# A change to a kernel

A Trainium2 kernel in Tile. Each change is traced through the code before it is run; then its result is given, and at the end why.

## The inputs

From the reference program:

~~~python
kernel_name = 'mk_adj_resnorm_d2_adj_256_068f74'
~~~

The reference program's inputs, by name, type and shape:

~~~text
x: float32 [2708, 256]
adj: float32 [2708, 2708]
L0_gnn_W1: float32 [64, 256]
L0_gnn_W2: float32 [64, 64]
L0_gnn_W3: float32 [64, 256]
L0_gnn_U1: float32 [2, 256, 256]
L0_gnn_U2: float32 [2, 256, 256]
L0_gnn_ln_g: float32 [256]
L0_gnn_ln_b: float32 [256]
L1_gnn_W: float32 [4, 256, 64]
L1_gnn_a: float32 [4, 128, 1]
~~~

## The kernel

This version passes the check below. Parts that the changes do not touch are left out, as marked.

~~~python
from contextlib import ExitStack
import concourse.bass as bass
import concourse.tile as tile
from concourse import mybir
from concourse.masks import make_identity
from concourse._compat import with_exitstack
F32 = mybir.dt.float32
BF16 = mybir.dt.bfloat16
I32 = mybir.dt.int32
AF = mybir.ActivationFunctionType
ALU = mybir.AluOpType
AX = mybir.AxisListType
PSUM = bass.MemoryType.PSUM
P = 128
# ... lines 15 to 17 left out
CHUNK = 512
CHUNKS_0, SORTED_0 = 16, 56
CHUNKS_1, SORTED_1 = 28, 48
SEGS = 7
GUESS = (-15.51493, 1.904322, -0.01908268)
# ... lines 23 to 31 stand in the diff
    ctx: ExitStack,
    tc: tile.TileContext,
    x: bass.AP,
    adj: bass.AP,
    adjT: bass.AP,
    w1T: bass.AP,
    w2T: bass.AP,
    w3T: bass.AP,
    u1T: bass.AP,
    u2T: bass.AP,
    ln_g: bass.AP,
    ln_b: bass.AP,
    gat_w: bass.AP,
    gat_a: bass.AP,
    out: bass.AP,
):
    nc = tc.nc
    N, D = x.shape
    DA = w1T.shape[1]
    STEPS = u1T.shape[0]
    H, _, FO = gat_w.shape
    DC = D // P
    NT = (N + P - 1) // P
    rows = [P] * 16 + [110] * 6
    assert sum(rows) == N and len(rows) == NT
# ... lines 57 to 62 stand in the diff
            groups[-1].append(t)
        else:
            groups.append([t])
    assert STEPS == 2 and DC == 2 and DA == 64 and H * FO == D
    const = ctx.enter_context(tc.tile_pool(name="const", bufs=1))
    small = ctx.enter_context(tc.tile_pool(name="small", bufs=4))
    def by_tile(dst, src, nt0=0, nt1=NT):
        t = nt0
        while t < nt1:
            u = t
            while u < nt1 and rows[u] == rows[t]:
                u += 1
            nc.sync.dma_start(
                dst[: rows[t], t - nt0 : u - nt0, :],
                src[off[t] : off[u]].rearrange("(t p) d -> p t d", p=rows[t]),
# ... lines 78 to 87 left out
    kept = ctx.enter_context(tc.tile_pool(name="kept", bufs=1, space=bass.MemoryType.DRAM))
# ... lines 89 to 97 left out
        for t0 in range(0, NT, step):
# ... lines 99 to 115 left out
        nc.scalar.activation(dst, src, AF.Copy, accum_out=sq)
        nc.gpsimd.tensor_scalar(nm, sq, -1.0 / D, None, op0=ALU.mult)
        yield
        nc.scalar.activation(dst, src, AF.Square, bias=nm, accum_out=sq)
# ... lines 120 to 123 left out
        nc.scalar.activation(dst, src, AF.Identity, scale=rs, bias=nb)
    def sources(t, pool, room, queue=nc.sync):
# ... lines 126 to 129 left out
        xT = pool.tile([P, DC, P], F32, name="xT")
# ... lines 131 to 158 left out
    GT = 8
    spans = [list(range(g, min(g + GT, NT))) for g in range(0, NT, GT)]
    GW = GT * rows[0]
# ... lines 162 to 166 left out
    line = const.tile([GT * H, P], F32, name="line")
    def share(g, tr):
# ... lines 169 to 174 left out
        nc.scalar.activation(line[:k, :m], tr[:k, 0, :m], AF.Exp, scale=1.0 - NEG_SLOPE)
# ... lines 176 to 183 left out
                    lines[2 * k + h].partition_broadcast(P),
                )
    first = list(range(GT, NT - LATE)) + list(range(GT)) + list(range(NT - LATE, NT))
# ... lines 187 to 193 stand in the diff
        nc.scalar.activation(bar, bar, AF.Square)
        if j in spans[g]:
            own = bar[:, off[j] - i0 : off[j + 1] - i0]
            nc.vector.tensor_tensor(own, own, ident[:k, :k], op=ALU.max)
# ... lines 198 to 204 stand in the diff
        grp = groups[n]
        tr = ps.tile([P, 4, P], F32, name="tr")
        for q, t in enumerate(grp):
            nc.tensor.transpose(
                tr[: rows[t], q, :m], e[:m, off[t] : off[t + 1]], ident[:m, :m]
            )
        eT = pool.tile([P, 4, P], F32, name="eT")
        k = rows[grp[0]]
        copy(eT[:k, : len(grp), :m], tr[:k, : len(grp), :m])
        return eT
    def weigh(acc, ahead, m, value, turn_next, between=None):
        for n, grp in enumerate(groups):
            eT, ahead = ahead, turn_next(n + 1)
            for q, t in enumerate(grp):
                nc.tensor.matmul(
                    acc, eT[: rows[t], q, :m], value(t),
                    start=(t == 0), stop=(t == NT - 1),
                )
            if between:
                between(n)
        return ahead
# ... lines 226 to 231 stand in the diff
            w2_sb = w0.tile([P, DA], F32, name="w2_sb")
            u_sb = w0.tile([P, STEPS, 2, DC, D], F32, name="u_sb")
            load_x(xe)
            nc.scalar.dma_start(w1_sb, w1T.rearrange("(c p) e -> p c e", p=P))
            nc.scalar.dma_start(w3_sb, w3T.rearrange("(c p) e -> p c e", p=P))
            for s in range(STEPS):
                nc.scalar.dma_start(w2_sb[s * DA : (s + 1) * DA, :], w2T)
            for s in range(STEPS):
                for k, u in enumerate((u1T, u2T)):
                    nc.scalar.dma_start(u_sb[:, s, k], u[s].rearrange("(c p) e -> p c e", p=P))
            NB = 24
            halves = w0.tile([P, NB], F32, name="halves")
            for k in range(NB):
                nc.gpsimd.memset(halves[:, k : k + 1], 2.0 ** (-k))
            keep = l0.enter_context(tc.tile_pool(name="keep", bufs=1))
            ep = l0.enter_context(tc.tile_pool(name="ep", bufs=2))
            wk = l0.enter_context(tc.tile_pool(name="wk", bufs=1))
            tpp = l0.enter_context(tc.tile_pool(name="tpp", bufs=4))
            adjp = l0.enter_context(tc.tile_pool(name="adjp", bufs=2))
            ps_lg = l0.enter_context(tc.tile_pool(name="ps_lg", bufs=2, space=PSUM))
            ps_tr = l0.enter_context(tc.tile_pool(name="ps_tr", bufs=2, space=PSUM))
            ps_ac = l0.enter_context(tc.tile_pool(name="ps_ac", bufs=2, space=PSUM))
# ... lines 254 to 259 left out
            def project(s, t, src):
                m = rows[t]
                lo, hi = s * DA, (s + 1) * DA
# ... lines 263 to 265 left out
                xT = rowp.tile([P, DC, P], F32, name="xT")
                nc.scalar.copy(xT[:, :, :m], tp[:, :, :m])
                pj = ps_sm.tile([P, 3, P], F32, name="sm")
                for n, w in enumerate((w1_sb, w3_sb)):
                    for c in range(DC):
                        nc.tensor.matmul(
                            pj[lo:hi, n, :m], w[:, c, :], xT[:, c, :m],
                            start=(c == 0), stop=(c == DC - 1),
                        )
                h1 = rowp.tile([P, P], F32, name="h1")
                nc.scalar.copy(h1[lo:hi, :m], pj[lo:hi, 0, :m])
                nc.scalar.copy(kT[lo:hi, off[t] : off[t + 1]], pj[lo:hi, 1, :m])
                nc.tensor.matmul(
                    pj[lo:hi, 2, :m], w2_sb[lo:hi, :], h1[lo:hi, :m], start=True, stop=True
                )
                nc.scalar.copy(qT[lo:hi, off[t] : off[t + 1]], pj[lo:hi, 2, :m])
            def scores(s, t):
                m = rows[t]
                lo, hi = s * DA, (s + 1) * DA
                e = ep.tile([P, N], F32, name="e")
                for c0, w in chunks:
                    lg = ps_lg.tile([P, CHUNK], F32, name="lg")
                    nc.tensor.matmul(
                        lg[:m, :w], qT[lo:hi, off[t] : off[t + 1]], kT[lo:hi, c0 : c0 + w],
# ... lines 290 to 307 stand in the diff
                    nc.vector.scalar_tensor_tensor(
                        scr[:m], e[:m], cand[:m], e[:m],
                        op0=ALU.is_ge, op1=ALU.mult, accum_out=mass[:m],
                    )
                jumps = [8, 4, 2, 1]
                for k, j in enumerate(jumps):
                    evaluate()
                    nxt = jumps[k + 1] if k + 1 < len(jumps) else 0
                    up, down = 2.0 ** nxt, 2.0 ** (nxt - j)
                    nc.vector.tensor_scalar(
                        hit[:m], mass[:m], tau[:m], up - down, op0=ALU.is_ge, op1=ALU.mult
                    )
# ... lines 320 to 326 stand in the diff
                    evaluate()
                    low = min(k + 1, NB - 1)
                    nc.vector.scalar_tensor_tensor(
                        hit[:m], mass[:m], tau[:m], bits[:m, k : k + 1],
                        op0=ALU.is_ge, op1=ALU.mult,
                    )
                    nc.vector.scalar_tensor_tensor(
                        cand[:m], hit[:m], bits[:m, low : low + 1], cand[:m],
                        op0=ALU.subtract, op1=ALU.add,
                    )
                theta = cand
                nc.vector.scalar_tensor_tensor(
                    e[:m], e[:m], theta[:m], e[:m],
# ... lines 340 to 359 stand in the diff
                count = wk.tile([P, N], F32, name="scr")
                nc.vector.tensor_tensor_scan(
                    count[:m], same[:m], same[:m], 0.0, op0=ALU.add, op1=ALU.max
                )
                nc.vector.scalar_tensor_tensor(
                    same[:m], count[:m], need[:m], same[:m], op0=ALU.is_ge, op1=ALU.mult
                )
                nc.vector.scalar_tensor_tensor(
# ... lines 368 to 374 stand in the diff
                m = rows[t]
                ac = ps_ac.tile([P, CHUNK], F32, name="ac")
                def turn_next(n):
                    return turned(e, m, n, tpp, ps_tr, nc.scalar.copy) if n < len(groups) else None
                weigh(ac[:m, :D], turn_next(0), m, lambda j: cur[: rows[j], j, 0:D], turn_next)
                nc.scalar.activation(dst, ac[:m, :D], AF.Copy, scale=rden[:m])
            def walk(s, t, dst):
                m = rows[t]
                blk = adjp.tile([P, NT, P], F32, name="blk")
                by_tile(blk[:, :, :m], adjT[:, off[t] : off[t + 1]])
                cur, w = (xe, D + 1) if s == 0 else (xf1, D)
                ac = ps_ac.tile([P, CHUNK], F32, name="ac")
                for j in range(NT):
                    nc.tensor.matmul(
                        ac[:m, :w], blk[: rows[j], j, :m], cur[: rows[j], j, 0:w],
                        start=(j == 0), stop=(j == NT - 1),
# ... lines 391 to 397 stand in the diff
                nc.vector.tensor_add(own[:m], ac[:m, :D], cur[:m, t, 0:D])
                nc.vector.tensor_scalar(dst, own[:m], r, None, op0=ALU.mult)
            def finish(t, xf2, xa2):
                m = rows[t]
                terms = (xf1[:m, t, :], xa1[:m, t, :], xf2[:m], xa2[:m])
                yT = rowp.tile([P, STEPS * 2 * DC, P], F32, name="yT")
                for n in range(STEPS):
# ... lines 405 to 411 left out
                    nc.scalar.copy(yT[:, 2 * DC * n : 2 * DC * (n + 1), :m], tp[:, :, :m])
                zp = ps_ac.tile([P, CHUNK], F32, name="ac")
                us = u_sb.rearrange("p s k c e -> p (s k c) e")
                for n in range(STEPS * 2 * DC):
# ... lines 416 to 429 left out
            for s in range(STEPS):
                cur = xe if s == 0 else xa1
                ahead = scores(s, 0)
                for t in range(NT):
                    m = rows[t]
                    e, tau = ahead
                    if t + 1 < NT:
                        ahead = scores(s, t + 1)
                    if s == 0:
                        xf, xa = xf1[:, t, :], xa1[:, t, :]
                    else:
                        xf = rowp.tile([P, D], F32, name="xf2")
                        xa = rowp.tile([P, D], F32, name="xa2")
                    walk(s, t, xf[:m])
                    rden = top_p(t, e, tau)
                    attend(t, e, rden, cur, xa[:m])
                    if s == 0:
                        project(1, t, xa)
                    else:
                        finish(t, xf, xa)
            for t in range(NT):
                for _ in sources(t, rowp, lambda: ps_tr.tile([P, 4, P], F32, name="tr")):
# ... lines 452 to 461 stand in the diff
        ps_lg, ps_wk, ps_at, ps_tr = (
            l0.enter_context(tc.tile_pool(name=name, bufs=bufs, space=PSUM))
            for name, bufs in (("ps_lg", 2), ("ps_wk", 1), ("ps_at", 1), ("ps_tr", 2))
        )
        HN = N // 2
        pieces = [(c, min(CHUNK, HN - c)) for c in range(0, HN, CHUNK)]
# ... lines 468 to 474 stand in the diff
        w2_sb = tmp[:DA, P : P + DA]
        w1_sb = heldp.tile([P, D], F32, name="xa1")[:DA].rearrange("p (c d) -> p c d", c=DC)
# ... lines 477 to 479 left out
            nc.scalar.dma_start(wkqk[:, :, 2 * h, :], w3T.rearrange("(c p) e -> p c e", p=P))
        xm = keep.tile([P, NT, D], F32, name="xm")
# ... lines 482 to 488 stand in the diff
            c = pool.tile([P, width], F32, name=name)
            nc.gpsimd.memset(c, value)
# ... lines 491 to 493 left out
        minus1 = constant("minus1", -1.0)
        power = constant("power", -STEP[4])
        ones = constant("ones", 1.0, 1, const)
        place = w0.tile([P, 8], F32, name="place")
        for k in range(8):
            nc.gpsimd.memset(place[:, k : k + 1], float(k))
        facts = [
            [
                constant(f"fact{s}{k}", v, NT, const)
                for k, v in enumerate((1.0, 1.0, 0.0, float(sorted_[s]), 0.0))
            ]
            for s in range(STEPS)
# ... lines 506 to 510 left out
        ba = keepb.tile([P, NT, D], F32, name="ba")
        qT = keep.tile([P, N], F32, name="qT")
        dram = l0.enter_context(tc.tile_pool(name="dram", bufs=1, space=bass.MemoryType.DRAM))
# ... lines 514 to 519 stand in the diff
            tr = ps_tr.tile([P, 4, P], F32, name="tr")
            for c in range(DC):
                nc.tensor.transpose(tr[:DA, c, :], w1_raw[:, c, :], ident)
            nc.vector.tensor_copy(w1_sb, tr[:DA, 0:DC, :])
            for c in range(DC):
                tr = ps_tr.tile([P, 4, P], F32, name="tr")
# ... lines 526 to 529 left out
        def project(s, c0, w, pj, xT, copy_q, copy_k):
            for lo, hi, h in ((c0, min(c0 + w, HN), 0), (max(c0, HN), c0 + w, 1)):
                if lo >= hi:
                    continue
                here, there = slice(h * DA, (h + 1) * DA), slice((1 - h) * DA, (2 - h) * DA)
                at = slice(lo - c0, hi - c0)
                for c in range(DC):
                    nc.tensor.matmul(
                        pj[:, at], wkqk[:, c, h : h + 2].rearrange("p h e -> p (h e)"),
                        xT[:, c, at], start=(c == 0), stop=(c == DC - 1),
                    )
                copy_k(kT[s][here, lo - h * HN : hi - h * HN], pj[here, at])
                copy_q(qT[there, lo:hi], pj[there, at])
                nc.gpsimd.dma_start(qT[here, lo:hi], qT[there, lo:hi])
        def turn(src, m, tp, copy, xT=None):
            if xT is None:
                xT = rowp.tile([P, DC, P], F32, name="xT")
            for c in range(DC):
                nc.tensor.transpose(
                    tp[:, c, :m], src[:m, c * P : (c + 1) * P], ident[:m, :m]
                )
            copy(xT[:, :, :m], tp[:, 0:DC, :m])
            return xT
# ... lines 553 to 560 stand in the diff
                for h in range(2):
                    part = slice(h * DA, (h + 1) * DA)
                    nc.tensor.matmul(
# ... lines 564 to 566 left out
                nc.scalar.activation(
                    halves[:m, :, c0 : c0 + w], lg[:m, :, :w], AF.Exp,
                    accum_out=zp[:m, n : n + 1],
# ... lines 570 to 575 left out
            tau = new("tau", m)
            nc.gpsimd.tensor_scalar(tau, z, TOP_P, None, op0=ALU.mult)
            return e, z, tau
        def new(name, m):
            return small.tile([P, 1], F32, name=name)[:m]
        def tally(t, e, rth, func, name):
            m = rows[t]
# ... lines 583 to 589 stand in the diff
            m = rows[t]
            y, slope, rth = (new(k, m) for k in ("y", "slope", "rth"))
            nc.gpsimd.tensor_copy(y, z.bitcast(I32))
# ... lines 593 to 599 left out
            nc.scalar.activation(rth, slope, AF.Exp, scale=y, bias=nguess0[:m])
            sign = tally(t, e, rth, AF.Sign, "sign")
            pos, kept, g, rth1 = (new(k, m) for k in ("pos", "kept", "g", "rth1"))
            nc.gpsimd.tensor_scalar(pos, sign, 0.5, N / 2 + 0.5, op0=ALU.mult, op1=ALU.add)
            nc.gpsimd.tensor_tensor(pos, pos, minus1[:m], op=ALU.pow)
            nc.gpsimd.tensor_mul(kept, tau, rth)
            yield
            over = tally(t, e, rth, AF.Relu, "over")
# ... lines 608 to 620 left out
        def bound(t, e, z, tau, rth, sign, over):
            m = rows[t]
            inv, kept, g, hi, huge = (new(k, m) for k in ("inv", "kept", "g", "hi", "huge"))
            nc.vector.tensor_scalar(
                inv, sign, 0.5, N / 2 + 0.5, op0=ALU.mult, op1=ALU.add
            )
            nc.vector.reciprocal(inv, inv)
            nc.vector.scalar_tensor_tensor(
                kept, tau, rth, over, op0=ALU.mult, op1=ALU.subtract
# ... lines 630 to 632 left out
            nc.vector.tensor_scalar(g, g, JUMP[2], None, op0=ALU.max)
            nc.vector.reciprocal(hi, rth)
            nc.vector.scalar_tensor_tensor(hi, hi, g, g, op0=ALU.mult, op1=ALU.mult)
# ... lines 636 to 648 stand in the diff
            cand = sortp.tile([P, CHUNKS_1, 8], F32, name="cand")[:m, : parts[s]]
            for n in range(parts[s]):
                if n == parts[s] // 2:
                    yield
                nc.vector.max(cand[:, n, :], src[:m, n * size : min(N, (n + 1) * size)])
            return cand
        def settle(s, t, e, cand, tau):
            m = rows[t]
            want = sorted_[s]
            _, nxt, most, above, left = (f[:m, t : t + 1] for f in facts[s])
            nc.vector.tensor_reduce(most, cand[:, :, 7], axis=AX.X, op=ALU.max)
            flat = cand.rearrange("p n k -> p (n k)")
            work = sortp.tile([P, CHUNKS_1 * 8], F32, name="work")[:m, : parts[s] * 8]
            top = sortp.tile([P, SORTED_0], F32, name="top")[:m, :want]
# ... lines 663 to 666 left out
            sums = sortp.tile([P, SORTED_0], F32, name="sums")[:m, :want]
            nc.vector.tensor_tensor_scan(sums, top, top, 0.0, op0=ALU.add, op1=ALU.max)
            nc.vector.scalar_tensor_tensor(
                sums, sums, tau, top, op0=ALU.subtract, op1=ALU.is_ge, accum_out=left
            )
            nc.vector.tensor_tensor_reduce(
                sums, sums, top, 1.0, 0.0, op0=ALU.mult, op1=ALU.max, accum_out=nxt
            )
            nc.vector.tensor_scalar(
                sums, top, nxt, None, op0=ALU.is_gt, op1=ALU.add, accum_out=above
            )
            key = e
            if s:
                yield
                need = new("need", m)
                upto = small.tile([P, SEGS], F32, name="upto")[:m]
                nc.vector.tensor_add(need, above, left)
                nc.vector.tensor_scalar(
                    need, need, -1.0, float(want), op0=ALU.mult, op1=ALU.add
                )
                nc.vector.tensor_scalar(work, flat, nxt, None, op0=ALU.is_equal)
# ... lines 688 to 695 left out
                nc.vector.tensor_scalar(wants[:m, t], upto, need, None, op0=ALU.add)
                few = sortp.tile([P, SEGS, 8], F32, name="few")[:m]
                none = sortp.tile([P, SEGS, 8], F32, name="none")[:m]
                nc.vector.tensor_tensor(
                    few, place[:m].unsqueeze(1).to_broadcast([m, SEGS, 8]),
                    wants[:m, t].unsqueeze(2).to_broadcast([m, SEGS, 8]), op=ALU.is_lt,
                )
                nc.vector.tensor_scalar(none, few, -1.0, None, op0=ALU.add)
                nc.vector.scalar_tensor_tensor(
# ... lines 705 to 720 stand in the diff
            if s:
                seen = yield from survey(t, e, z, tau)
                src, rest = bound(t, e, z, tau, *seen)
            else:
                src, rest = e, tau
# ... lines 726 to 741 stand in the diff
            blocks = [load(*queue[0]), load(*queue[1])]
            yield
            for n, (s, t, j0, j1) in enumerate(queue):
                m = rows[t]
                cur, w = (xe, D + 1) if s == 0 else (xm, D)
                while s and unfinished:
                    yield True
                blk = blocks.pop(0)
                if n + 2 < len(queue):
                    blocks.append(load(*queue[n + 2]))
                if j0 == 0:
                    ac = ps_wk.tile([P, CHUNK], F32, name="walk")
# ... lines 754 to 756 left out
                    else:
                        ca = finp.tile([P, D], F32, name="ca", bufs=4)
                    if s:
                        cb = finp.tile([P, D], F32, name="cb")
                        nc.sync.dma_start(ca[:m], x[off[t] : off[t + 1], :])
# ... lines 762 to 777 left out
        def after_walk0(t, ac, ca):
# ... lines 779 to 781 left out
            xf = rowp.tile([P, D + 1], F32, name="xf")
# ... lines 783 to 786 left out
            nc.gpsimd.tensor_add(xm[:m, t, :], xf[:m, :D], ca[:m])
            unfinished.remove(t)
        pair = []
        def after_attention0(t, xa):
            m = rows[t]
            yield
            if t % 2 == 0:
                pair[:] = [rowp.tile([P, DC, 2 * P], F32, name="xT2", bufs=1)]
            both = pair[0]
            xT = both[:, :, m * (t % 2) : m * (t % 2 + 1)]
            tp = ps_tr.tile([P, 4, P], F32, name="tr")
            turn(xa, m, tp, nc.scalar.copy, xT)
            yield
            if t % 2:
                pj = ps_tr.tile([P, 4, P], F32, name="tr").rearrange("p a b -> p (a b)")
                project(1, off[t - 1], 2 * m, pj, both, nc.scalar.copy, nc.scalar.copy)
                yield
            terms2(t, xT)
        def terms1(t, xT):
            m = rows[t]
# ... lines 807 to 813 stand in the diff
            nc.scalar.copy(cs[:m], cy[:m, 0:D])
            nc.scalar.copy(xe[:m, t, 0:D], cy[:m, D : 2 * D])
            nc.gpsimd.dma_start(c1[t][:m], cs[:m])
        def terms2(t, xT):
            m = rows[t]
# ... lines 819 to 825 stand in the diff
            nc.scalar.copy(cs[:m], cy[:m, 0:D])
            nc.scalar.copy(ba[:m, t, :], cy[:m, D : 2 * D])
            nc.gpsimd.dma_start(c2[t][:m], cs[:m])
# ... lines 829 to 835 stand in the diff
            while t not in held:
                yield
            nc.gpsimd.tensor_add(xt, ca[:m], cb[:m])
            nc.gpsimd.tensor_add(xt, xt, xw)
            nc.gpsimd.tensor_add(xt, xt, held.pop(t)[:m])
            nc.gpsimd.tensor_add(ca[:m], ca[:m], b_sb[:m])
            if t < NT - LATE:
                yield
# ... lines 844 to 849 stand in the diff
        owed = [0]
        def advance(parts):
            for g in list(parts):
                if next(g, parts) is parts:
                    parts.remove(g)
        def slot(spend, begin=None):
            advance(going)
# ... lines 857 to 862 stand in the diff
                owed[0] -= 1
# ... lines 864 to 873 stand in the diff
                if s and t == NT - 2:
                    share(0, ps_tr.tile([P, 4, P], F32, name="tr"))
# ... lines 876 to 884 stand in the diff
                            nc.gpsimd.dma_start(c3[t][:m], xa[:m])
                            stored.add(t)
                        elif s:
                            held[t] = xa
                        else:
# ... lines 890 to 908 stand in the diff
            for c in range(DC):
                nc.sync.dma_start(
                    wg[:, c], gat_w[:, c * P : (c + 1) * P, :].rearrange("h p o -> p h o")
                )
            nc.sync.dma_start(
# ... lines 914 to 919 stand in the diff
                    lo = FO * (1 - k)
                    nc.vector.tensor_mul(pr, wg[:, c], ga[:, :, lo : lo + FO])
                    nc.vector.tensor_reduce(
                        wx[:, c, D + k * H : D + (k + 1) * H], pr, axis=AX.X, op=ALU.add
                    )
        x_turned = ba.rearrange("p t d -> p (t d)")[:, : DC * N].rearrange(
            "p (c n) -> p c n", c=DC
        )
        def turn_x(grp):
            k = rows[grp[0]]
            w, c0 = k * len(grp), off[grp[0]]
            tp = ps_lg.tile([P, 2, CHUNK], F32, name="lg")
            for c in range(DC):
                for q, t in enumerate(grp):
# ... lines 934 to 937 left out
            for c, copy in enumerate((nc.scalar.copy, nc.vector.tensor_copy)):
                copy(x_turned[:, c, c0 : c0 + w], tp[:, c, :w])
            return c0, w
        with tc.manual_schedule(engines=engines):
            query_weights()
            ahead = turn_x(groups[0])
            for n in range(len(groups)):
                c0, w = ahead
                if n + 1 < len(groups):
                    ahead = turn_x(groups[n + 1])
                pj = ps_tr.tile([P, 4, P], F32, name="tr").rearrange("p a b -> p (a b)")
                project(
                    0, c0, w, pj, x_turned[:, :, c0 : c0 + w],
                    nc.scalar.copy, nc.vector.tensor_copy,
                )
            ahead = []
            for n in range(10):
# ... lines 955 to 968 stand in the diff
            while doing:
                slot(NT)
        def verdict(room):
            good = small.tile([P, 2, NT], F32, name="good")
            for s, r in enumerate(sorted_):
                z, nxt, most, above, left = facts[s]
                ok, more = good[:, s, :], small.tile([P, NT], F32, name="more")
                nc.vector.tensor_tensor(ok, most, nxt, op=ALU.is_le)
                nc.vector.scalar_tensor_tensor(
                    ok, nxt, 0.0, ok, op0=ALU.is_gt, op1=ALU.mult
# ... lines 979 to 1023 left out
    def layer1(ep, adjp, r=None, verdict=None, early=()):
        l1 = ExitStack()
        pp, rp, pj, keep = (
            l1.enter_context(tc.tile_pool(name=name, bufs=bufs))
# ... lines 1028 to 1031 left out
        ps_v = l1.enter_context(tc.tile_pool(name="ps_v", bufs=1, space=PSUM))
# ... lines 1033 to 1037 left out
        def settle(g, t, val, den, u, last):
            m = rows[t]
            cols = slice(off[t] - off[spans[g][0]], off[t + 1] - off[spans[g][0]])
            for q in range(2):
                nc.tensor.transpose(u[:m, q, :], val[:, q, cols], ident)
            nc.tensor.transpose(u[:m, 2, :], den[:, cols], ident)
            rden = small.tile([P, H], F32, name="rden")
            nc.vector.reciprocal(
                rden[:m], u[:m, 2, :].rearrange("p (h o) -> p h o", h=H)[:, :, 0]
            )
            res = pp.tile([P, H, FO], F32, name="res", bufs=5)
            sums = u[:m, 0:2, :].rearrange("p q (h o) -> p (q h) o", h=2)
            if last and t % 2:
                nc.vector.tensor_tensor(
                    res[:m], sums, rden[:m].unsqueeze(2).to_broadcast([m, H, FO]), op=ALU.mult
                )
            else:
                for h in range(H):
                    nc.scalar.activation(
                        res[:m, h, :], sums[:, h, :], AF.Copy, scale=rden[:m, h : h + 1]
                    )
            yield
            flat = res[:m].rearrange("p h o -> p (h o)")
            nc.gpsimd.tensor_add(flat, flat, xe[:m, t, 0:D])
            yield
            o = pp.tile([P, D], F32, name="o")[:m]
            if last:
                st = small.tile([P, 6], F32, name="ln_st")[:m]
                mv = small.tile([P, 2], F32, name="ln_mv")[:m]
                ve, rs, nb = (small.tile([P, 1], F32, name=f"ln_{k}")[:m] for k in ("ve", "rs", "nb"))
                nc.vector.bn_stats(st, flat)
                nc.vector.bn_aggr(mv, st)
                nc.vector.tensor_scalar(ve, mv[:, 1:2], LN_EPS, None, op0=ALU.add)
                nc.gpsimd.tensor_tensor(rs, ve, minus_half[:m], op=ALU.pow)
                nc.gpsimd.tensor_scalar(nb, mv[:, 0:1], rs, -1.0, op0=ALU.mult, op1=ALU.mult)
                yield
                nc.scalar.activation(o, flat, AF.Identity, scale=rs, bias=nb)
                nc.sync.dma_start(out[off[t] : off[t + 1], :], o)
                return
            yield from layernorm_beside(o, flat, m)
            yield
            nc.scalar.dma_start(out[off[t] : off[t + 1], :], o)
# ... lines 1080 to 1091 left out
        targets, masks, probs, acc = {0: r}, {}, {}, {}
# ... lines 1093 to 1100 left out
        def weights(n):
            if n < len(order):
# ... lines 1103 to 1105 left out
                bar = masks.pop(n)
                for h, pt in enumerate(probs[n]):
                    nc.vector.scalar_tensor_tensor(
                        pt[:k, :gw], targets[g][h // 2][:k, h % 2, :gw], tj[:k, j, h : h + 1],
                        bar, op0=ALU.max, op1=ALU.mult,
# ... lines 1111 to 1160 left out
        rest, running = [], []
# ... lines 1162 to 1184 left out
        for n in range(0, len(order), 2):
# ... lines 1186 to 1189 left out
            if i == 0:
                acc = [
# ... lines 1192 to 1194 left out
            last = i + 2 == NT
            if last:
                val = pp.tile([P, 2, GW], F32, name="val", bufs=1)
                den = pp.tile([P, GW], F32, name="den", bufs=1)
            for u in (n, n + 1):
                for k in range(2):
                    values(u, (2 * k, 2 * k + 1))
                    if last and u > n:
                        for c, (c0, w) in enumerate(cuts[g]):
                            copy = nc.scalar.copy if c == 0 else nc.vector.tensor_copy
# ... lines 1205 to 1209 left out
            if last:
                for c, (c0, w) in enumerate(cuts[g]):
                    copy = nc.scalar.copy if c == 0 else nc.vector.tensor_copy
                    copy(den[:, c0 : c0 + w], acc[2][c][:, :w])
                assert not rest
                rest = [(g, t, val, den) for t in spans[g]]
# ... lines 1216 to 1218 left out
        homes = [ps_v.tile([P, CHUNK], F32, name=f"acc{k}_{c}") for k in range(2) for c in range(2)]
# ... lines 1220 to 1227 left out
    with ExitStack() as both:
        adjp = both.enter_context(tc.tile_pool(name="adjp", bufs=3))
        ep = both.enter_context(tc.tile_pool(name="ep", bufs=3))
# ... lines 1231 to 1234 left out
    with tc.If(flag > 0):
        general_layer0()
        with ExitStack() as again:
            adjp = again.enter_context(tc.tile_pool(name="adjp", bufs=3))
            ep = again.enter_context(tc.tile_pool(name="ep", bufs=3))
# ... lines 1240 to 1255 left out
def kernel(**inputs):
# ... lines 1257 to 1263 left out
    for name, source, order in _ARGS:
# ... lines 1265 to 1267 left out
        args.append(
            nc.dram_tensor(
# ... lines 1270 to 1274 left out
    args.append(nc.dram_tensor("out_0_dram", shape, dt, kind="ExternalOutput").ap())
# ... lines 1276 to 1279 left out
~~~

## The check

Each version is built for the chip and then run in the instruction-level simulator with its race detector on. The run must end, and the outputs must be finite and agree with the reference within bounds. A version can fail by a data race, a semaphore race, a deadlock, NaN or inf, wrong values, a read of memory that it has not written, or a refusal by the build. The simulator fills memory that was never written with NaN and refuses most reads of bytes that still belong to an earlier tile. Tile gives a tile its slot at its first write; tiles of one tag take their slots in the order in which the code first writes them, while other ready work may be reordered; a deadlock over slots is found when the kernel is built.

## Change 1, to the kernel above

~~~diff
--- before.py
+++ after.py
@@ -23,9 +23,11 @@
 STEP = (0.8376, 6.606, 0.9177, 3.68, 3.28)
 JUMP = (0.665, 13.0, 0.2)
 NARROW = 26.0
+START = (4, 2)
 SPEND_BETWEEN, SPEND_1 = 7, (7, 6, 7, 7, 6, 7)
 HELD, WAITING = 6, 4
 LN2 = 0.6931471805599453
+SIDE, SQ, FIRST = 32, 4, 6
 Z_LOW, Z_HIGH = 1e-25, 1e30
 @with_exitstack
 def kernel_body(
@@ -57,6 +59,7 @@
     off = [sum(rows[:t]) for t in range(NT + 1)]
     chunks = [(c, min(CHUNK, N - c)) for c in range(0, N, CHUNK)]
     HT = NT // 2
+    WIDE, MASKED = NT * P, N + P - min(rows)
     groups = []
     for t in range(NT):
         if groups and len(groups[-1]) < 4 and rows[groups[-1][0]] == rows[t]:
@@ -187,7 +190,7 @@
     def neighbours(g, j, adjp):
         k = rows[j]
         i0, i1 = off[spans[g][0]], off[spans[g][-1] + 1]
-        bar = adjp.tile([P, NT - HT, P], F32, name="blk")
+        bar = adjp.tile([P, GT, P], F32, name="blk")
         bar = bar.rearrange("p t d -> p (t d)")[:k, : i1 - i0]
         nc.sync.dma_start(bar, adjT[off[j] : off[j + 1], i0:i1])
         nc.scalar.activation(bar, bar, AF.Sign)
@@ -198,7 +201,7 @@
         return bar
     def room(pool):
         return [
-            pool.tile([P, N], F32, name="e")[:, : 2 * GW].rearrange("p (h i) -> p h i", h=2)
+            pool.tile([P, WIDE], F32, name="e")[:, : 2 * GW].rearrange("p (h i) -> p h i", h=2)
             for _ in range(2)
         ]
     def turned(e, m, n, pool, ps, copy):
@@ -226,6 +229,7 @@
     def general_layer0():
         with ExitStack() as l0:
             rowp = l0.enter_context(tc.tile_pool(name="rowp", bufs=2))
+            few = l0.enter_context(tc.tile_pool(name="few", bufs=4))
             w0 = l0.enter_context(tc.tile_pool(name="w0", bufs=1))
             w1_sb = w0.tile([P, DC, DA], F32, name="w1_sb")
             w3_sb = w0.tile([P, DC, DA], F32, name="w3_sb")
@@ -290,18 +294,18 @@
                         start=True, stop=True,
                     )
                     nc.scalar.copy(e[:m, c0 : c0 + w], lg[:m, :w])
-                nmx = small.tile([P, 1], F32, name="nmx")
+                nmx = few.tile([P, 1], F32, name="nmx")
                 nc.vector.tensor_reduce(nmx[:m], e[:m], axis=AX.X, op=ALU.max, negate=True)
-                z = small.tile([P, 1], F32, name="z")
+                z = few.tile([P, 1], F32, name="z")
                 nc.scalar.activation(e[:m], e[:m], AF.Exp, bias=nmx[:m], accum_out=z[:m])
-                tau = small.tile([P, 1], F32, name="tau")
+                tau = few.tile([P, 1], F32, name="tau")
                 nc.vector.tensor_scalar(tau[:m], z[:m], TOP_P, None, op0=ALU.mult)
                 return e, tau
             def top_p(t, e, tau):
                 m = rows[t]
-                cand = small.tile([P, 1], F32, name="cand")
-                mass = small.tile([P, 1], F32, name="mass")
-                hit = small.tile([P, 1], F32, name="hit")
+                cand = few.tile([P, 1], F32, name="cand")
+                mass = few.tile([P, 1], F32, name="mass")
+                hit = few.tile([P, 1], F32, name="hit")
                 nc.vector.memset(cand, 2.0 ** (-15 + 8))
                 def evaluate():
                     scr = wk.tile([P, N], F32, name="scr")
@@ -320,7 +324,7 @@
                     nc.vector.scalar_tensor_tensor(
                         cand[:m], hit[:m], down, cand[:m], op0=ALU.add, op1=ALU.mult
                     )
-                bits = small.tile([P, NB], F32, name="bits")
+                bits = few.tile([P, NB], F32, name="bits")
                 nc.vector.tensor_scalar(bits[:m], halves[:m], cand[:m], None, op0=ALU.mult)
                 nc.vector.tensor_add(cand[:m], cand[:m], bits[:m, 1:2])
                 for k in range(1, NB):
@@ -340,20 +344,20 @@
                     op0=ALU.is_ge, op1=ALU.mult, accum_out=mass[:m],
                 )
                 same = wk.tile([P, N], BF16, name="same")
-                n_same = small.tile([P, 1], F32, name="n_same")
+                n_same = few.tile([P, 1], F32, name="n_same")
                 nc.vector.tensor_scalar(
                     same[:m], e[:m], theta[:m], None,
                     op0=ALU.is_equal, op1=ALU.add, accum_out=n_same[:m],
                 )
-                ntheta = small.tile([P, 1], F32, name="ntheta")
+                ntheta = few.tile([P, 1], F32, name="ntheta")
                 nc.vector.tensor_scalar(ntheta[:m], theta[:m], -1.0, None, op0=ALU.mult)
-                rth = small.tile([P, 1], F32, name="rth")
+                rth = few.tile([P, 1], F32, name="rth")
                 nc.vector.reciprocal(rth[:m], theta[:m])
-                above = small.tile([P, 1], F32, name="above")
+                above = few.tile([P, 1], F32, name="above")
                 nc.vector.scalar_tensor_tensor(
                     above[:m], n_same[:m], ntheta[:m], mass[:m], op0=ALU.mult, op1=ALU.add
                 )
-                need = small.tile([P, 1], F32, name="need")
+                need = few.tile([P, 1], F32, name="need")
                 nc.vector.tensor_sub(need[:m], tau[:m], above[:m])
                 nc.vector.tensor_mul(need[:m], need[:m], rth[:m])
                 nc.vector.tensor_scalar(need[:m], need[:m], 0.5, 1.0, op0=ALU.max, op1=ALU.add)
@@ -368,7 +372,7 @@
                     e[:m], same[:m], ntheta[:m], e[:m],
                     op0=ALU.mult, op1=ALU.add, accum_out=mass[:m],
                 )
-                rden = small.tile([P, 1], F32, name="rden")
+                rden = few.tile([P, 1], F32, name="rden")
                 nc.vector.reciprocal(rden[:m], mass[:m])
                 return rden
             def attend(t, e, rden, cur, dst):
@@ -391,7 +395,7 @@
                     )
                 r = rinv[:m, t : t + 1]
                 if s == 0:
-                    rsum = small.tile([P, 1], F32, name="rsum")
+                    rsum = few.tile([P, 1], F32, name="rsum")
                     nc.vector.tensor_scalar(rsum[:m], ac[:m, D : D + 1], 1.0, None, op0=ALU.add)
                     nc.vector.reciprocal(r, rsum[:m])
                 own = rowp.tile([P, D], F32, name="own")
@@ -452,10 +456,10 @@
                     pass
     def fast_layer0(ep, adjp):
         l0 = ExitStack()
-        heldp, finp, rowp, tpp, w0, keep, sortp, keepb, wk = (
+        heldp, finp, rowp, turns, w0, keep, sortp, keepb, wk = (
             l0.enter_context(tc.tile_pool(name=name, bufs=bufs))
             for name, bufs in (
-                ("heldp", HELD), ("finp", 2), ("rowp", 2), ("tpp", 3), ("w0", 1),
+                ("heldp", HELD), ("finp", 2), ("rowp", 2), ("turns", 3), ("w0", 1),
                 ("keep", 1), ("sortp", 1), ("keepb", 1), ("wk", 1),
             )
         )
@@ -468,7 +472,14 @@
         parts = (CHUNKS_0, CHUNKS_1)
         sorted_ = (SORTED_0, SORTED_1)
         seg = -(-N // CHUNKS_1) * (CHUNKS_1 // SEGS)
-        u_sb = w0.tile([P, 2, DC, STEPS, D], F32, name="u_sb")
+        def half():
+            return turns.tile([P, FIRST, SQ, SIDE, 2], F32, name="eT")
+        u_sb = [
+            half().rearrange("p g r b u -> p (g r b u)")[:, : DC * STEPS * D].rearrange(
+                "p (c s d) -> p c s d", c=DC, s=STEPS
+            ),
+            w0.tile([P, DC, STEPS, D], F32, name="u_sb"),
+        ]
         wkqk = w0.tile([P, DC, 3, DA], F32, name="wkqk")
         tmp = heldp.tile([P, D], F32, name="xa1")
         w1_raw = tmp[:, 0:P].rearrange("p (c e) -> p c e", c=DC)
@@ -482,7 +493,7 @@
         load_x(xm)
         for s in range(STEPS):
             for k, u in enumerate((u1T, u2T)):
-                nc.sync.dma_start(u_sb[:, k, :, s], u[s].rearrange("(c p) e -> p c e", p=P))
+                nc.sync.dma_start(u_sb[k][:, :, s], u[s].rearrange("(c p) e -> p c e", p=P))
         nc.sync.dma_start(g_sb, ln_g.partition_broadcast(P))
         nc.sync.dma_start(b_sb, ln_b.partition_broadcast(P))
         def constant(name, value, width=1, pool=w0):
@@ -514,6 +525,8 @@
         c1 = [dram.tile([P, D], F32, name=f"c1_{t}") for t in range(NT)]
         c2 = [dram.tile([P, D], F32, name=f"c2_{t}") for t in range(NT)]
         c3 = {t: dram.tile([P, D], F32, name=f"c3_{t}") for t in range(NT - WAITING)}
+        scr = wk.tile([P, MASKED], F32, name="scr")
+        nc.gpsimd.memset(scr[:, N:], 0.0)
         kT = [wk.tile([P, HN], F32, name="junk"), keep.tile([P, HN], F32, name="kT1")]
         rinv = keep.tile([P, NT], F32, name="rinv")
         def query_weights():
@@ -553,8 +566,8 @@
         def scores(s, t):
             m = rows[t]
             cols = slice(off[t], off[t + 1])
-            e = ep.tile([P, N], F32, name="e")
-            halves = e.rearrange("p (h n) -> p h n", h=2)
+            e = ep.tile([P, WIDE], F32, name="e")
+            halves = e[:, :N].rearrange("p (h n) -> p h n", h=2)
             zp = small.tile([P, 3], F32, name="zp")
             for n, (c0, w) in enumerate(pieces):
                 lg = ps_lg.tile([P, 2, CHUNK], F32, name="lg")
@@ -583,7 +596,7 @@
             acc = new(name, m)
             junk = wk.tile([P, HN], F32, name="junk").bitcast(BF16)
             nc.scalar.activation(
-                junk[:m], e[:m], func, scale=rth, bias=minus1[:m], accum_out=acc
+                junk[:m], e[:m, :N], func, scale=rth, bias=minus1[:m], accum_out=acc
             )
             return acc
         def survey(t, e, z, tau):
@@ -636,13 +649,14 @@
             nc.vector.tensor_scalar(huge, kept, NARROW, 1e38, op0=ALU.is_lt, op1=ALU.mult)
             nc.vector.tensor_add(hi, hi, huge)
             low, rest = new("low", m), new("rest", m)
-            scr = wk.tile([P, N], F32, name="scr")
             nc.vector.scalar_tensor_tensor(
-                scr[:m], e[:m], hi, e[:m], op0=ALU.is_lt, op1=ALU.mult, accum_out=low
+                scr[:m, :N], e[:m, :N], hi, e[:m, :N], op0=ALU.is_lt, op1=ALU.mult, accum_out=low
             )
             nc.vector.tensor_sub(rest, low, z)
             nc.vector.tensor_add(rest, rest, tau)
             return scr, rest
+        def blocks_of(e):
+            return e.rearrange("p (q g b u) -> p q g b u", q=SQ, g=NT // 2, u=2)
         def candidates(s, t, src):
             m = rows[t]
             size = -(-N // parts[s])
@@ -705,16 +719,29 @@
                     few, few, nxt, none, op0=ALU.mult, op1=ALU.add
                 )
                 yield
-                key = wk.tile([P, N], F32, name="scr")
+                key = scr
                 for k in range(SEGS):
                     cut = slice(k * seg, min(N, (k + 1) * seg))
                     nc.vector.match_replace(key[:m, cut], few[:, k, :], e[:m, cut], 3e38)
             yield
             den, rden = new("den", m), new("rden", m)
             nc.vector.scalar_tensor_tensor(
-                e[:m], key[:m], nxt, e[:m], op0=ALU.is_gt, op1=ALU.mult, accum_out=den
+                scr[:m, :N], key[:m, :N], nxt, e[:m, :N],
+                op0=ALU.is_gt, op1=ALU.mult, accum_out=den,
             )
             nc.vector.reciprocal(rden, den)
+            squares = blocks_of(e)
+            for t0, t1 in ((0, 16), (16, NT)):
+                for u in range(2):
+                    src = scr[:, off[t0 + u] : off[t0 + u] + P]
+                    src = bass.AP(
+                        src.tensor, src.offset,
+                        [src.ap[0], (2 * rows[t0], (t1 - t0) // 2), (1, P)],
+                    )
+                    nc.vector.transpose(
+                        squares[:, :, t0 // 2 : t1 // 2, :, u].rearrange("p q g b -> p g q b"),
+                        src.rearrange("p g (q a) -> p g q a", q=SQ),
+                    )
             return rden
         def search(s, t):
             e, z, tau = yield from scores(s, t)
@@ -726,16 +753,29 @@
             yield
             cand = yield from candidates(s, t, src)
             yield
-            ready[t] = e, (yield from settle(s, t, e, cand, rest))
+            ready[t] = yield from settle(s, t, e, cand, rest)
+            moves.extend((t, k, e) for k in range(2))
+        def move():
+            while moves and len(homes) < most[0]:
+                t, k, e = moves.pop(0)
+                homes[t, k] = home = half()
+                squares = blocks_of(e)
+                g0, g1 = ((0, FIRST), (FIRST, NT // 2))[k]
+                for r in range(SQ):
+                    for q in range(SQ):
+                        nc.sync.dma_start(
+                            home[q * SIDE : (q + 1) * SIDE, : g1 - g0, r],
+                            squares[r * SIDE : (r + 1) * SIDE, q, g0:g1],
+                        )
         def walks():
             queue = [
                 (s, t, j0, j1)
-                for s in range(STEPS) for t in range(NT) for j0, j1 in ((0, HT), (HT, NT))
+                for s in range(STEPS) for t in range(NT) for j0, j1 in ((0, 8), (8, 16), (16, NT))
             ]
             def load(s, t, j0, j1):
                 m = rows[t]
-                blk = adjp.tile([P, NT - HT, P], F32, name="blk")
-                if (s, t) < (0, 2):
+                blk = adjp.tile([P, GT, P], F32, name="blk")
+                if (s, t, j0) < (0, 1, 8):
                     nc.gpsimd.memset(blk[:, :, 0:1], 0.0)
                 by_tile(blk[:, :, :m], adjT[:, off[t] : off[t + 1]], j0, j1)
                 return blk
@@ -807,7 +847,7 @@
             cy = ps_tr.tile([P, 4, P], F32, name="tr").rearrange("p a b -> p (a b)")
             for c in range(DC):
                 nc.tensor.matmul(
-                    cy[:m], xT[:, c, :], u_sb[:, 0, c].rearrange("p s e -> p (s e)"),
+                    cy[:m], xT[:, c, :], u_sb[0][:, c].rearrange("p s e -> p (s e)"),
                     start=(c == 0), stop=(c == DC - 1),
                 )
             cs = rowp.tile([P, D], F32, name="cs")
@@ -819,7 +859,7 @@
             cy = ps_tr.tile([P, 4, P], F32, name="tr").rearrange("p a b -> p (a b)")
             for c in range(DC):
                 nc.tensor.matmul(
-                    cy[:m], xT[:, c, :m], u_sb[:, 1, c].rearrange("p s e -> p (s e)"),
+                    cy[:m], xT[:, c, :m], u_sb[1][:, c].rearrange("p s e -> p (s e)"),
                     start=(c == 0), stop=(c == DC - 1),
                 )
             cs = rowp.tile([P, D], F32, name="cs")
@@ -829,7 +869,7 @@
         def finish(t, ac, ca, cb):
             m = rows[t]
             xt = xe[:m, t, 0:D]
-            xw = rowp.tile([P, D], F32, name="xw")[:m]
+            xw = rowp.tile([P, D + 1], F32, name="xf")[:m, :D]
             nc.vector.tensor_add(xw, ac[:m, :D], xm[:m, t, :])
             yield
             nc.scalar.activation(xw, xw, AF.Copy, scale=rinv[:m, t : t + 1])
@@ -844,6 +884,7 @@
                 yield from norms(t, ca)
                 yield from sources(t, rowp, lambda: ps_tr.tile([P, 4, P], F32, name="tr"))
         going, doing, unfinished, stored = [], [], set(), set()
+        moves, homes, most = [], {}, [2]
         early = []
         ready, held = {}, {}
         stream = walks()
@@ -857,6 +898,7 @@
             if begin and begin[1] < NT:
                 going.append(search(*begin))
                 next(going[-1])
+            move()
             advance(doing)
             owed[0] += spend
             while owed[0] > 0:
@@ -864,10 +906,9 @@
                 if next(stream, True):
                     break
         def step(s, cur, spend):
-            turned_first = None
             for t in range(NT):
                 m = rows[t]
-                e, rden = ready[t]
+                rden = ready.pop(t)
                 ac = ps_at.tile([P, CHUNK], F32, name="att")
                 if s == 0 and t == NT - 1:
                     next(stream)
@@ -876,9 +917,17 @@
                 if s and t == NT - 1:
                     ahead.extend(room(ep))
                     spread(0, ahead)
-                def between(n):
-                    last = n == len(groups) - 1
-                    if last:
+                for n, grp in enumerate(groups):
+                    for j in grp:
+                        k, g = divmod(j // 2, FIRST)
+                        nc.tensor.matmul(
+                            ac[:, :D],
+                            homes[t, k][: rows[j], g, :, :, j % 2].rearrange("p r b -> p (r b)"),
+                            cur[: rows[j], j, 0:D], start=(j == 0), stop=(j == NT - 1),
+                        )
+                        if j in (2 * FIRST - 1, NT - 1):
+                            del homes[t, k]
+                    if n == len(groups) - 1:
                         xa = heldp.tile([P, D], F32, name="xa1")
                         nc.scalar.activation(xa[:m], ac[:m, :D], AF.Copy, scale=rden)
                         if s and t in c3:
@@ -890,19 +939,9 @@
                             doing.append(after_attention0(t, xa))
                     if s and (t, n) == (NT - 1, len(groups) - 2):
                         early.extend(neighbours(0, j, adjp) for j in first[:2])
-                    slot(spend[n], (s, t + 3) if n == len(groups) - 2 else None)
-                def turn_next(n):
-                    u = t + n // len(groups)
-                    if u == NT:
-                        return None
-                    return turned(ready[u][0], rows[u], n % len(groups), tpp, ps_tr, nc.scalar.copy)
-                turned_first = weigh(
-                    ac[:m, :D], turned_first or turn_next(0), m,
-                    lambda j: cur[: rows[j], j, 0:D], turn_next, between,
-                )
-                ready.pop(t)
+                    slot(spend[n], (s, t + 3) if n == START[s] else None)
         def layer1_weights():
-            tmp = wk.tile([P, N], F32, name="scr")
+            tmp = ep.tile([P, WIDE], F32, name="e")
             wg = tmp[:, 0 : DC * D].rearrange("p (c h o) -> p c h o", c=DC, h=H)
             ga = tmp[:, DC * D : DC * D + 2 * D].rearrange("p (h o) -> p h o", h=H)
             pr = tmp[:, DC * D + 2 * D : DC * D + 3 * D].rearrange("p (h o) -> p h o", h=H)
@@ -914,6 +953,7 @@
                 ga.rearrange("p h o -> p (h o)"),
                 gat_a.rearrange("h o u -> (h o u)").partition_broadcast(P),
             )
+            yield
             for c in range(DC):
                 nc.gpsimd.tensor_copy(wx[:, c, 0:D], wg[:, c].rearrange("p h o -> p (h o)"))
                 for k in range(2):
@@ -955,14 +995,18 @@
                 slot(0, (0, n // 4) if n in (0, 4, 9) else None)
                 for t in range(n * NT // 10, (n + 1) * NT // 10):
                     terms1(t, x_turned[:, :, off[t] : off[t + 1]])
-            layer1_weights()
+                if n == 5:
+                    weights = layer1_weights()
+                    next(weights)
+            next(weights, None)
+            most[0] = 3
             step(0, xm, [0] * len(groups))
             while doing:
                 slot(SPEND_BETWEEN)
             for t in range(3):
                 for n in range(6):
                     slot(SPEND_BETWEEN, None if n else (1, t))
-                    if (t, n) == (2, 2):
+                    if (t, n) == (2, 3):
                         break
             step(1, ba, SPEND_1)
             owed[0] = 0
~~~

### Trace

1. Hunks in order.
 - Constants START, SIDE, SQ, FIRST; WIDE and MASKED.
 - `neighbours`, `load`: `blk` becomes [P, GT, P]. `room`, `scores`: `e` becomes [P, WIDE].
 - `general_layer0`: small tiles move to pool `few`.
 - Pool `tpp` becomes `turns`, 3 slots of tag `eT`; `u_sb` splits, one half in an `eT` slot.
 - `scr` becomes one kept tile with a zeroed tail. `tally` and `bound` slice to N.
 - `settle` writes its product to `scr`, then makes four DVE transposes into `e`.
 - New `move`: 16 DMAs per half on sync. Walk queue in three blocks.
 - `finish` takes tag `xf`. `step` multiplies straight from `homes`. `layer1_weights` uses an `e` tile and becomes a generator. Search start moves for s = 1.

2. Sizes. rows = 16×128 + 6×110, so N = 2708, NT = 22, WIDE = 2816, MASKED = 2708 + 128 − 110 = 2726. `blocks_of` splits 4·11·32·2 = 2816, equal to WIDE. `half()` holds 6·4·32·2 = 1536 floats. `u_sb[0]` needs 2·2·256 = 1024, so the slice fits. A `blk` of 8·128 = 1024 columns covers `neighbours` (at most 1024) and blocks of 8, 8 and 6 tiles.

3. Does the hand-built access pattern stay inside `scr`? For t0 = 0 the step is 256, count 8; with u = 1 the last start is 1920, end 2048. For t0 = 16 the step is 220, count 3; u = 1 starts at off[17] = 2158 and last at 2598, end 2726. That equals MASKED. Columns 2708..2725 are covered by `nc.gpsimd.memset(scr[:, N:], 0.0)` on all 128 partitions. Only dim 0 steps partitions, as the Trainium skill's SBUF page requires.

4. Are rows 110..127 of `scr` written when t ≥ 16? Search 0 of s = 0 writes `scr[:m, :N]` with m = 128, and tiles up to 15 do likewise, so those rows hold finite old products. They only form output rows m..127 of `ac`, and `ac[:m, :D]` is all that is read.

5. Layout. The skill says the DVE transposes independent 32×32 blocks. Thus squares[32r+a, q, g, b, u] = scr[32r+b, tile 2g+u, 32q+a]. `move` copies squares[32r.., q] to home[32q.., :, r], so home[32q+a, g, r, b, u] = scr[32r+b, tile, 32q+a]. Partition is the source column and (r b) the output row: exactly lhsT. (r b) merges, strides 64 and 2, into one step of 2. For j = 11, divmod(5, 6) = (0, 5); j = 12 gives (1, 0); j = 21 gives (1, 4), within the 5 moved groups. The four transposes cover g 0..7 and 8..10 for both u, so every byte moved is written.

6. In-place use. For s = 1, `key = scr` is both input and output of one elementwise instruction at identical addresses; harmless. For s = 0, `key` is `e` and `e` is overwritten only by transposes, after the product.

7. Can another search overwrite `scr` between `bound` and the product? In s = 1 searches start 6 slots apart: warm-up 6, 6, then from t = 2 slots n = 1, 2, 3 and step slots 0, 1, 2 give 6, then 6 each. The old steady spacing was also 6, with a single-slot `scr` tag whose live range crossed the same yields; overlap there would have blocked the slot. For s = 0 the `scr` write and its reads lie in one segment without a yield. The windows do not cross.

8. Home slots. While terms1 needs `u_sb[0]`, `most[0]` is 2: one plus two is three slots. All terms1 calls are traced before `most[0] = 3`. Step t: (t,0) is deleted after j = 11, at n = 2, and (t,1) after j = 21. So (t+1,1) can move in the slot of n = 2, and the next (t+2,0) at n = 5. Each new home waits only for matmuls already traced.

9. Is each home present in time? The old code needed ready[t+3] by `turn_next` at (t+2, 5), which is 12 advances after a start at (t, 4). Now s = 0 has 13 and s = 1 has 15 before step t+3, and `move` runs after `advance(going)` in the same slot. At (t+2, 2) with s = 1 only (t+2, 1) is held before `move`, so both halves fit. Search 0 has 9 advances in the warm-up, the same number as before.

10. Slots of `e`, three. Warm-up: e_0 at n = 0, e_1 at n = 4, the weights tile at n = 5, e_2 at n = 9. The fourth needs e_0 or the weights tile released. In slot 9 the search starts before `move()`. If search 0 finishes only in that slot, its DMA reads are traced after the first write of e_2. Those DMAs sit on sync and wait on DVE transposes traced earlier, not on e_2's ScalarE writes, so no printed cycle appears. The exact yields of `scores` and part of `settle` are left out; this stays a small doubt.
 - Later, at (t, 2) with s = 1, e_{t+3} takes e_t's slot. Search t had 12 advances at (t−1, 2), so both halves had moved. `room(ep)` at t = 21 finds e_21 moved too.

11. Sync queue: could a `blk` load ahead of home DMAs block them for ever? `load(*queue[n + 2])` reuses the slot of block n−1, whose matmuls are already traced. For the early `neighbours`, the budget before (21, 4) is at least 16·7 + 21·40 + 27 = 979, above 44·22 = 968 if a unit is one matmul; the loop body is left out, but the budget rose by 7 over the old one.

12. Others. `xf` in `finish` is reused only after `unfinished` empties, two slots as `xw` had. `few` in `general_layer0` is a pool, the one in `settle` a local. `most` in `settle` and `verdict` is local and does not disturb `most[0]`. Memsets of `blk` now hit four blocks, covering three slots. Space: turns +12288, u_sb −4096, blk −4608, xw −2048, e +1296, scr +72, small tags about −1500: growth near 1.4 KB; the total cannot be formed.

13. Weighing. Nothing certain was found. The riskiest new access is the wide transpose read of `scr`, closed by the memset of `scr[:, N:]` and MASKED = 2726. Remaining risks are the `e` slot at n = 9 (deadlock) and space. A pass is forecast.

Verdict before the run: it passes the check (chance of passing: 69 in 100).

### Result

The version passed the check. It also gave the right result on a Trainium2 chip.

## Why change 1 passed

A near version read memory that it had not written, or went out of bounds:

~~~text
RuntimeError: Attempt to read data for sbuf tensor scr_679 (id: 84) accessed memory that's potentially conflicting with
  - scr_512 (line 661, id: 62)
~~~

From that version to this one:

~~~diff
--- before.py
+++ after.py
@@ -526,5 +526,6 @@
         c2 = [dram.tile([P, D], F32, name=f"c2_{t}") for t in range(NT)]
         c3 = {t: dram.tile([P, D], F32, name=f"c3_{t}") for t in range(NT - WAITING)}
-        initial = []
+        scr = wk.tile([P, MASKED], F32, name="scr")
+        nc.gpsimd.memset(scr[:, N:], 0.0)
         kT = [wk.tile([P, HN], F32, name="junk"), keep.tile([P, HN], F32, name="kT1")]
         rinv = keep.tile([P, NT], F32, name="rinv")
@@ -649,5 +650,4 @@
             nc.vector.tensor_add(hi, hi, huge)
             low, rest = new("low", m), new("rest", m)
-            scr = masked()
             nc.vector.scalar_tensor_tensor(
                 scr[:m, :N], e[:m, :N], hi, e[:m, :N], op0=ALU.is_lt, op1=ALU.mult, accum_out=low
@@ -658,10 +658,4 @@
         def blocks_of(e):
             return e.rearrange("p (q g b u) -> p q g b u", q=SQ, g=NT // 2, u=2)
-        def masked():
-            scr = wk.tile([P, MASKED], F32, name="scr")
-            if not initial:
-                initial.append(True)
-                nc.gpsimd.memset(scr[:, N:], 0.0)
-            return scr
         def candidates(s, t, src):
             m = rows[t]
@@ -697,5 +691,4 @@
             )
             key = e
-            scr = None if s else masked()
             if s:
                 yield
@@ -727,5 +720,5 @@
                 )
                 yield
-                key = scr = masked()
+                key = scr
                 for k in range(SEGS):
                     cut = slice(k * seg, min(N, (k + 1) * seg))
~~~

The weakest point is the padded read. The last u = 1 window starts at column 2598 and ends at 2726, 18 columns past N = 2708, while the later writes of `scr` stop at N. The matmuls use only `rows[j]` partitions of a home, so the values in those 18 columns do not reach the result, but the checker accepts the read only if they were written in the very tile being read.

The passing version makes one `scr = wk.tile([P, MASKED], F32, name="scr")` and runs `nc.gpsimd.memset(scr[:, N:], 0.0)` on it. `bound` and `settle` then write inside that tile, and `key = scr` takes no new one.

The near version called `masked()` in each place. Each call made a new tile of tag `scr`, but `if not initial` let only the first receive the memset. The tail of a later tile was never written under that tile. The message fits: a read of `scr_679` touched bytes that still count as `scr_512`. The pair of instructions is likely a transpose source read of the tail against the first memset; the message names tiles, not instructions.

The deciding rule is the checker's: it refuses most reads of bytes that still belong to an earlier tile, and the read through the new tile here was one of them. It comes from the stated check and the message. The near version's behaviour on a chip is not shown.

The trace in hindsight. Step 3 decided it: it recounted the end at 2726 and closed the tail with the memset, and step 13 named the same access. It did not spell out that one lasting tile is what makes a single memset enough, though step 1 notes "one kept tile". Step 7, on overlapping searches in the single `scr`, leaned on the earlier slot tag. Step 10 left the `e` slots at n = 9 open, over left-out yields, and step 12 could not total the space. The simulator and chip passes settle these for this input: the build found no cycle and no lack of space, and the values agreed.

To carry over. When a padding region is zeroed once and read past the columns written later, check that every read goes through the same tile object that was zeroed, not a later tile of the same tag.
